# A change to a kernel

A Trainium2 kernel in raw Bass. Each change is traced through the code before it is run; then its result is given, and at the end why.

## The inputs

From the reference program:

~~~python
kernel_name = 'mk_flamingo_gated_d1_seqx_r8_f49a71'
~~~

The reference program's inputs, by name, type and shape:

~~~text
x: float32 [32, 64, 128]
ctx_1024: float32 [32, 64, 128]
g_xattn: float32 [1]
g_ffn: float32 [1]
L0_xattn_wq: float32 [128, 128]
L0_xattn_bq: float32 [128]
L0_xattn_wk: float32 [128, 128]
L0_xattn_bk: float32 [128]
L0_xattn_wv: float32 [128, 128]
L0_xattn_bv: float32 [128]
L0_xattn_wo: float32 [128, 128]
L0_xattn_bo: float32 [128]
L0_ffn_Wr: float32 [128, 8]
L0_ffn_br: float32 [8]
L0_ffn_Wg: float32 [8, 128, 512]
L0_ffn_Wu: float32 [8, 128, 512]
L0_ffn_Wd: float32 [8, 512, 128]
~~~

## The kernel

This version passes the check below. Parts that the changes do not touch are left out, as marked.

~~~python
from contextlib import ExitStack, contextmanager
import concourse.bass as bass
from concourse import mybir
ALU = mybir.AluOpType
ACT = mybir.ActivationFunctionType
AX = mybir.AxisListType
F32 = mybir.dt.float32
F16 = mybir.dt.float16
BF16 = mybir.dt.bfloat16
I32 = mybir.dt.int32
P = 128
NEG = -1.0e30
EPS = 1.0e-5
class LoopChain:
    def __init__(self, eng, chain, steps, turns):
        self.eng, self.chain, self.steps, self.turns = eng, chain, steps, turns
        self.snap = eng.snap
    @contextmanager
    def Fori(self, start, end):
        with self.eng.Fori(start, end) as i:
            self.chain.turn(i - start, self.steps)
            yield i
        self.chain.end(self.turns)
class Chain:
    def __init__(self, eng, sem):
        self.eng, self.sem, self.base, self.n, self.steps = eng, sem, 0, 0, 0
    def __call__(self, instruction):
        instruction.then_inc(self.sem, 1)
        self.n += 1
        self.eng.wait_ge(self.sem, self.base + self.n)
    def turn(self, i, steps):
        self.start, self.steps = self.n, steps
        self.base = self.eng.snap(i * steps)
    def end(self, turns):
        assert self.n - self.start == self.steps, (self.n - self.start, self.steps)
        self.base, self.n = 0, self.start + self.steps * turns
def flamingo_gated_block(nc, x, ctx_in, g_xattn, g_ffn, wq, bq, wk, bk, wv, bv, wo, bo, Wr, br, Wg, Wu, Wd, out):
    B, T, D = x.shape
    E, _, H = Wg.shape
    HEADS = 16
    HD = D // HEADS
    SCALE = HD ** -0.5
    N = B * T
    NT = N // P
    NQ = NT // 4
    RS4 = 4
    HC = H // P
    K = 2
    FT = (N * K) // P + E - 1
    TRASH = E * N
    XROWS = TRASH + (FT - N * K // P) * P
    R6 = 6
    XW = 2 * D + 2
    assert (T, D, HD, HC, NQ, E, FT) == (64, P, 8, 4, 4, 8, 39)
    x_t = x.rearrange("(t b) q c -> (b q) t c", b=2)
    c_t = ctx_in.rearrange("(t b) q c -> (b q) t c", b=2)
    out_t = out.rearrange("(t b) q c -> (b q) t c", b=2)
    with ExitStack() as ctx:
        def sb(name, shape, dt):
            return ctx.enter_context(nc.sbuf_tensor(name, shape, dt))
        def sem(name):
            return ctx.enter_context(nc.semaphore(name))
        def dram(name, shape, dt):
            return nc.dram_tensor(name, shape, dt, kind="Internal").ap()
# ... lines 65 to 67 left out
        X = sb("X", [P, NT, D], F32)
        C = sb("C", [P, NT, D], F32)
        XN = sb("XN", [P, 2, 4, D], F32)
        xT = sb("xT", [P, 2, 512], F32)
        cT = sb("cT", [P, 2, 512], F32)
        QKX = sb("QKX", [P, 2 * K * 4 * XW], F16)
        QK = QKX[:, 0:4096].rearrange("p (a n h t) -> p a n h t", a=2, n=2, h=2)
# ... lines 75 to 80 left out
        WO = sb("WO", [P, D], F32)
# ... lines 82 to 99 left out
        before = sb("before", [P, P], BF16)
        ones_b = sb("ones_b", [P, P], BF16)
        QE = sb("QE", [P, RS4, 8, 4, 64], F16)
        KS = sb("KS", [P, RS4, 4, P], F16)
        VB = sb("VB", [P, NT, HEADS, 36], F16)
        VW = HEADS * 36
        VR = sb("VR", [P, 4, VW], F16)
        VBf = VB[:, :, :, :].rearrange("p t h w -> p (t h w)")
        MX = sb("MX", [P, 2, 8, 2], F32)
        P32 = sb("P32", [P, 2, 512], F32)
        PH = sb("PH", [P, 2, 1024], F16)
        PL = sb("PL", [P, 2, 1024], F16)
        SM = sb("SM", [P, 8, 18], F32)
        RS = sb("RS", [P, 8, 2], F32)
        YA = VB[:, :, :, :].rearrange("p t h w -> p (t h w)")[:, 0:NT * K * D * 2].bitcast(F32)\
# ... lines 115 to 120 left out
        nt = sb("nt", [P, NT], F32)
        X2 = C
        O = sb("O", [P, 2, D], F32)
        OT = xT[:, 0, 0:2 * P].rearrange("p (a n) -> p a n", a=2)
# ... lines 125 to 128 left out
        XHL = [XHLa[:, 0], XHLa[:, 1], XHLb[:, 0], XHLb[:, 1]]
# ... lines 130 to 142 left out
        runs = sb("runs", [P, E], F32)
        gw = sb("gw", [P, NT, K], F32)
        cnt_i = sb("cnt_i", [1, E], I32)
        cnt_f = sb("cnt_f", [1, E], F32)
# ... lines 147 to 156 left out
        WS = sb("WS", [P, 2, 3, 512], F32)
        EW = 4 * H + 2 * D * HC
        WE = sb("WE", [P, E * EW], F16)
        XG = sb("XG", [P, R6, XW], F16)
        XGT = sb("XGT", [P, 2, 2, P], F16)
        QEf = QE[:, :, :, :, :].rearrange("p a r g t -> p (a r g t)").bitcast(F32)
        SG = QEf[:, 0:2 * H].rearrange("p (a n) -> p a n", a=2)
        HF = QEf[:, 2 * H:4 * H].rearrange("p (a n) -> p a n", a=2)
        HH = sb("HH", [P, 2, 2, H], F16)
        HT = sb("HT", [P, 2, 2, H], F16)
        YS = sb("YS", [P, R6, D], F32)
        bank = [ctx.enter_context(nc.psum_tensor(f"bank{i}", [P, 512], F32)) for i in range(8)]
        def down_half(e, k):
            w = WE[:, bass.ds(e * EW + 4 * H, 2 * D * HC)]
            return w.rearrange("p (h k n) -> p k h n", h=HC, k=2)[:, k]
        parts_k = parts[:, 0:4].rearrange("t c (d r g) k -> t r (c d) (g k)", r=4, g=4)
        parts_q = parts[:, 3:6].rearrange("t c (d r g) k -> t r (c d) (g k)", r=4, g=4)
        s_weights = sem("s_weights")
        s_x = [sem(f"s_x_in{i}") for i in range(NQ)]
        s_c = [sem(f"s_c_in{i}") for i in range(NQ)]
        s_pool = sem("s_pool")
        s_turns = sem("s_turns")
# ... lines 179 to 187 left out
        s_dve = sem("s_dve")
# ... lines 189 to 244 left out
        s_ysent = [sem(f"s_ysent{i}") for i in range(R6)]
        s_ya = [sem(f"s_ya{i}") for i in range(4)]
        s_pool_sum = sem("s_pool_sum")
        s_weighed = sem("s_weighed")
        s_fin = sem("s_fin")
        s_fin_pool = sem("s_fin_pool")
        s_out = sem("s_out")
        N_CONST = 14
        BATCHES = ((0, 1), (2, 3))
        N_W = 4 + 2 + 6
        block = ctx.enter_context(nc.Block())
        def experts(eng, ffn_step, bases=None):
            load = bases or (lambda first, n, turn: None)
            load(0, 2, 0)
            ffn_step(0, 0, 0, True, False, False)
            ffn_step(1, 1, 0, True, True, False)
            with eng.Fori(0, R6) as turn:
                i = eng.snap(turn * R6)
                load(i, R6 + 2, turn)
                for u in range(2, 2 + R6):
                    ffn_step(i + u, u, i, True, True, True)
            load(FT - 3, 3, R6)
            ffn_step(FT - 1, 2, R6 * R6, "last", True, True)
            ffn_step(FT, 3, R6 * R6, False, True, True)
            ffn_step(FT + 1, 4, R6 * R6, False, False, True)
        def attention(eng, lead, follow):
            def steps(t0, i):
                for u in range(4):
                    if not isinstance(t0, int) or t0 + u + 2 < NT:
                        lead(t0 + u + 2, (u + 2) % 4, i + (u + 2) // 4)
                    follow(t0 + u, u, i)
            lead(0, 0, 0)
            lead(1, 1, 0)
            steps(0, 0)
            with eng.Fori(1, NQ - 1) as i:
                steps(eng.snap(4 * i), i)
            steps(NT - 4, NQ - 1)
        def load_expert(eng, e, par):
            eng.dma_start(WS[:, par, 0, :], Wg[bass.ds(e, 1)].rearrange("o d h -> (o d) h")).then_inc(s_ws[par], 16)
            eng.dma_start(WS[:, par, 1, :], Wu[bass.ds(e, 1)].rearrange("o d h -> (o d) h")).then_inc(s_ws[par], 16)
            eng.dma_start(WS[:, par, 2, :].rearrange("p (c n) -> p c n", c=HC),
                          Wd[bass.ds(e, 1)].rearrange("o (c p) n -> p (o c) n", p=P)).then_inc(s_ws[par], 16)
        OCOL = 288
# ... lines 288 to 290 left out
        RKC = [8 * E, 0]
        def tiles(quarters):
            return slice(4 * quarters[0], 4 * quarters[-1] + 4)
        @block.sync
        def _(sp):
            for n, w in enumerate((wq, wk, wv, wo)):
                sp.dma_start(w_nat[:, n, :], w).then_inc(s_weights, 16)
            for t in range(NQ):
                sp.dma_start(X[:, 4 * t:4 * t + 4, :], x_t[:, 4 * t:4 * t + 4, :]).then_inc(s_x[t], 16)
            for t in range(NQ):
                sp.dma_start(C[:, 4 * t:4 * t + 4, :], c_t[:, 4 * t:4 * t + 4, :]).then_inc(s_c[t], 16)
            def write_parts(t, par):
                sp.wait_ge(s_lo, 3 * t + 2)
                for c, (q_half, k_half) in enumerate(((0, 0), (0, 1), (1, 0))):
                    for n, half in enumerate((q_half, k_half)):
                        sp.dma_start(parts[4 * t:4 * t + 4, 3 * (1 - n) + c].rearrange("t p k -> p t k"),
                                     QK[:, par, n, half, :].rearrange("p (t k) -> p t k", t=4)).then_inc(s_parts[par], 16)
            def load_stack(t, u):
                for r in range(4):
                    rows = slice(32 * r, 32 * r + 24)
                    sp.dma_start(QE[rows, u, :, r, :],
                                 parts_q[bass.ds(t, 1), r].rearrange("t p (a q) -> (t p) a q", q=64)).then_inc(s_stack[u], 16)
                sp.dma_start(KS[:, u, :, :].rearrange("p g k -> p (g k)"),
                             parts_k[bass.ds(t, 1)].rearrange("t r p k -> (t r) p k")).then_inc(s_stack[u], 16)
            sp.wait_ge(s_dconsts, 3)
            write_parts(0, 0)
            sp.wait_ge(s_parts[0], 96)
            for u in range(RS4):
                load_stack(u, u)
                if u + 1 < NQ:
                    write_parts(u + 1, (u + 1) % 2)
            for p_ in (0, 1):
                sp.wait_ge(s_parts[p_], 2 * 96)
            sp.wait_ge(s_consts, N_CONST)
            r_fill = routed.rearrange("(n p m) w -> n p m w", p=P, m=15)
            def fill_rows(n):
                sp.dma_start(r_fill[bass.ds(n, 1)].rearrange("o p m w -> (o p) m w"),
                             fill[:, :].unsqueeze(1).to_broadcast([P, 15, XW])).then_inc(s_fill, 16)
            with sp.Fori(0, NQ - 1) as i:
                for u in range(RS4):
                    sp.wait_ge(s_st[1], 4 * i + u + 1)
                    load_stack(4 * i + u + 4, u)
                    if u < 3:
                        fill_rows(3 * i + u)
            sp.wait_ge(s_fill, 16 * r_fill.shape[0])
            sp.wait_ge(s_sent, 16 * K * NT)
            sp.wait_ge(s_table, 2)
            def load_rows(j, u):
                row = sp.value_load(tile_row[0:1, bass.ds(j, 1)], min_val=0, max_val=XROWS - P)
                sp.dma_start(XG[:, u, :], routed[bass.ds(row, P), :]).then_inc(s_xg[u], 16)
            for j in range(R6):
                load_rows(j, j)
            with sp.Fori(1, 6) as i:
                for u in range(R6):
                    sp.wait_ge(s_ysent[u], i * 16)
                    load_rows(R6 * i + u, u)
            for u in range(FT - 6 * R6):
                sp.wait_ge(s_ysent[u], 6 * 16)
                load_rows(6 * R6 + u, u)
            for u in range(R6):
                sp.wait_ge(s_ysent[u], 16 * (7 if u < FT - 6 * R6 else 6))
            r_out = expert_out[0:N * K, :].rearrange("(t p k) n -> p t (k n)", p=P, k=K)
            for q in (0, 3, 1, 2):
                sp.dma_start(YA[:, 4 * q:4 * q + 4, :], r_out[:, 4 * q:4 * q + 4, :]).then_inc(s_ya[q], 16)
            for q in range(NQ):
                if q < NQ - 1:
                    sp.wait_ge(s_fin, q + 1)
                else:
                    sp.wait_ge(s_fin_pool, 1)
                sp.dma_start(out_t[:, 4 * q:4 * q + 4, :], X2[:, 4 * q:4 * q + 4, :]).then_inc(s_out, 16)
            sp.wait_ge(s_out, 16 * NQ)
        @block.gpsimd
        def _(pool):
            const = Chain(pool, s_consts)
            pool.memset(ident[:, :], 0.0).then_inc(s_pool, 1)
            pool.wait_ge(s_pool, 1)
            def diagonal(t):
                const(pool.affine_select(out=t[:, :], in_=t[:, :], compare_op=ALU.not_equal, fill=1.0,
                                         base=0, pattern=[[-1, P]], channel_multiplier=1))
            diagonal(ident)
            pool.memset(VB[:, :, :, :].rearrange("p t h w -> p (t h w)").bitcast(F32), 0.0)
            pool.memset(ident16[:, :], 0.0)
            pool.memset(identb[:, :], 0.0)
            pool.memset(mask_q[:, :], 0.0)
            pool.memset(shift_w[:, :, :], 0.0)
            pool.memset(shift_m[:, :, :], 0.0)
            pool.memset(before[:, :], 1.0)
            pool.memset(ones_b[:, :], 1.0)
            pool.memset(fill[:, :].bitcast(F32), 0.0).then_inc(s_pool, 1)
            pool.wait_ge(s_pool, 2)
            for t in (ident16, identb):
                diagonal(t)
            for r in (0, 1):
                m = mask_q[64 * r:64 * r + 64, :]
                const(pool.affine_select(out=m, in_=m, compare_op=ALU.is_ge, fill=NEG,
                                   base=0, pattern=[[-1, 64]], channel_multiplier=1))
            m = shift_w[0:64, :, :].rearrange("p v (b k) -> p (v b) k", b=2)
            const(pool.affine_select(out=m, in_=m, compare_op=ALU.is_ge, fill=NEG,
                               base=0, pattern=[[0, 16], [-1, 64]], channel_multiplier=1))
            m = shift_w[64:80, :, :].rearrange("p v (b k) -> p v b k", b=2)
            const(pool.affine_select(out=m, in_=m, compare_op=ALU.not_equal, fill=1.0,
                               base=0, pattern=[[-2, 8], [-1, 2], [0, 64]], channel_multiplier=1))
            m = shift_m[0:64, :, :].rearrange("p a (b k) -> p (a b) k", b=2)
            const(pool.affine_select(out=m, in_=m, compare_op=ALU.not_equal, fill=1.0,
                               base=0, pattern=[[0, 4], [-1, 64]], channel_multiplier=1))
            const(pool.affine_select(out=before[:, :], in_=before[:, :], compare_op=ALU.is_gt, fill=0.0,
                               base=0, pattern=[[1, P]], channel_multiplier=-1))
            const(pool.memset(VB[0:64, :, :, 8:9], 1.0))
            const(pool.memset(VB[64:P, :, :, 17:18], 1.0))
            const(pool.iota(eint[:, :], pattern=[[1, E]], channel_multiplier=0))
            const(pool.iota(jint[:, :], pattern=[[1, FT]], channel_multiplier=0))
            const(pool.memset(fill[:, 2 * D:XW].bitcast(I32), N * K))
            def low_halves(i, par):
                e = 2 * i + par
                pool.wait_ge(s_wh[par], i + 1)
                g_hi, u_lo = WE[:, bass.ds(e * EW, 2 * H)], WE[:, bass.ds(e * EW + 2 * H, 2 * H)]
                pool.tensor_tensor(u_lo, WS[:, par, 0:2, :].rearrange("p k n -> p (k n)"), g_hi, ALU.subtract)
                pool.tensor_tensor(down_half(e, 1),
                                   WS[:, par, 2, :].rearrange("p (h n) -> p h n", h=HC),
                                   down_half(e, 0),
                                   ALU.subtract).then_inc(s_wl[par], 1)
            def lead(t, u, i):
                pass
            def follow(t, u, i):
                if u % 2 and not (isinstance(t, int) and t == NT - 1):
                    low_halves(i, u // 2)
                    if not (isinstance(i, int) and i == NQ - 1):
                        pool.wait_ge(s_wl[u // 2], i + 1)
                        load_expert(pool, 2 * i + u // 2 + 2, u // 2)
# ... lines 420 to 423 left out
            ids = Chain(pool, s_ids)
            for q in range(NQ):
                ids(pool.iota(XHL[q][:, :, :, 2 * D:XW].bitcast(I32).rearrange("p k t o -> p k (t o)"),
                              pattern=[[1, K], [K * P, 4]], base=4 * K * P * q, channel_multiplier=K))
            attention(pool, lead, follow)
            pool.wait_ge(s_fill, 16 * 9)
            for n, quarters in enumerate(BATCHES):
                pool.wait_ge(s_pos, n + 1)
                for q in quarters:
                    pool.wait_ge(s_xhl, q + 1)
                    for k in range(K):
                        for j in range(4):
                            t = 4 * q + j
                            pool.indirect_dma_start(
                                out=routed[:, :], out_offset=bass.IndirectOffsetOnAxis(ap=pos[:, k, t:t + 1], axis=0),
                                in_=XHL[q][:, k, j, :], in_offset=None).then_inc(s_sent, 16)
            low_halves(NQ - 1, 1)
            last_row = pool.to_reg(N * K - 1)
            def scatter(j, u):
                pool.wait_ge(s_table, 2)
                pool.wait_ge(s_yev, j + 1)
                pool.sem_inc(s_turns, 1)
                pool.indirect_dma_start(
                    out=expert_out[:, :],
                    out_offset=bass.IndirectOffsetOnAxis(ap=XG[:, u, 2 * D:XW].bitcast(I32), axis=0),
                    in_=YS[:, u, :], in_offset=None,
                    bounds_check=last_row, oob_is_err=False).then_inc(s_ysent[u], 16)
# ... lines 451 to 455 left out
            sums = Chain(pool, s_pool_sum)
            quarter = slice(4 * (NQ - 1), 4 * NQ)
            for k in range(K):
                pool.wait_ge(s_weighed, k + 1)
                last = pool.tensor_tensor(X2[:, quarter, :], X2[:, quarter, :], YA[:, quarter, D * k:D * k + D], ALU.add)
                if k == 0:
                    sums(last)
            last.then_inc(s_fin_pool, 1)
        @block.scalar
        def _(act):
# ... lines 466 to 485 left out
            def rsqrt(v_ready, n, done, ts):
                act.wait_ge(v_ready, n)
                step(act.activation(lnv[:, ts], ve[:, ts], ACT.Ln))
                act.activation(r0[:, ts], lnv[:, ts], ACT.Exp, scale=-0.5).then_inc(done, 1)
            rsqrt(s_var, 1, s_rs, slice(0, NT))
            act.wait_ge(s_bias, 1)
            for t in range(NQ):
                par = t % 2
                act.wait_ge(s_tr, 2 * t + 1)
# ... lines 495 to 506 left out
                for b in (0, 1):
                    rows = slice(64 * b, 64 * b + 64)
                    v = act.activation(VB[rows, 4 * t:4 * t + 4, :, 9 * b:9 * b + 8],
                                       bank[6 + par][rows, :].rearrange("p (t h d) -> p t h d", t=4, d=HD), ACT.Copy)
                v.then_inc(s_hi, 1)
            def output_out(t, u):
                act.wait_ge(s_ot, t + 1)
                turned = bank[6][0:64, P:3 * P].rearrange("p (b r q) -> p r b q", b=2, r=2)
                for r in (0, 1):
                    last = act.activation(OT[64 * r:64 * r + 64, u % 2, :].rearrange("p (b q) -> p b q", b=2),
                                          turned[:, r], ACT.Copy)
                last.then_inc(s_otev, 1)
            def normed_out(q):
                act.wait_ge(s_x2t, q + 1)
                act.activation(XN2T[:, q % 2, :], xt_bank[q][:, :], ACT.Copy).then_inc(s_x2ev, 1)
            def weights_high(i, par):
                act.wait_ge(s_ws[par], 48 * (i + 1))
                act.activation(WE[:, bass.ds((2 * i + par) * EW, 2 * H)],
                               WS[:, par, 0:2, :].rearrange("p k n -> p (k n)"), ACT.Copy)
                act.activation(down_half(2 * i + par, 0),
                               WS[:, par, 2, :].rearrange("p (h n) -> p h n", h=HC), ACT.Copy).then_inc(s_wh[par], 1)
            def values(t, u):
                act.activation(VR[:, u, :], VBf[:, bass.ds(t * VW, VW)], ACT.Copy)
            def shift(u):
                act.activation(shift_m[64:80, u % 2, :], bank[6][0:16, 0:P], ACT.Copy, scale=-1.0).then_inc(s_shift, 1)
            def lead(t, u, i):
                if isinstance(t, int) and t == 1:
                    act.wait_ge(s_mt, 1)
                    shift(0)
                    act.wait_ge(s_lo, 3 * NQ)
                    values(0, 0)
            def follow(t, u, i):
                end = t if isinstance(t, int) else 2
                later = end > 0
                if end == NT - 2:
                    normed_out(1)
                for gp in (0, 1):
                    act.wait_ge(s_st[gp], t + 1)
                    if later:
                        act.wait_ge(s_pl[gp], t)
                    act.activation(P32[:, gp, :], bank[2 + gp][:, :], ACT.Exp).then_inc(s_exp[gp], 1)
                    act.wait_ge(s_exp[gp], t + 1)
                    act.activation(PH[:, u % 2, 512 * gp:512 * gp + 512], P32[:, gp, :], ACT.Copy).then_inc(s_ph[gp], 1)
                    if gp == 0 and end >= 2:
                        output_out(t - 2, u)
                if not (isinstance(t, int) and t == NT - 1):
                    shift(u + 1)
                    values(t + 1, (u + 1) % 4)
                if u % 2 and end != NT - 1:
                    weights_high(i, u // 2)
                if end == NT - 4:
                    rsqrt(s_rv, 1, s_rrs, tiles(BATCHES[0]))
                if end == NT - 3:
                    normed_out(0)
            attention(act, lead, follow)
            output_out(NT - 2, 0)
            output_out(NT - 1, 1)
            rsqrt(s_rv, 2, s_rrs, tiles(BATCHES[1]))
            weights_high(NQ - 1, 1)
            act.wait_ge(s_gin, 1)
            act.activation(m2[:, tiles(BATCHES[0])], m2[:, tiles(BATCHES[0])], ACT.Exp).then_inc(s_gexp, 1)
            for q in BATCHES[1]:
                normed_out(q)
            act.wait_ge(s_gin, 2)
            act.activation(m2[:, tiles(BATCHES[1])], m2[:, tiles(BATCHES[1])], ACT.Exp).then_inc(s_gexp, 1)
            def silu(s, p):
                act.wait_ge(s_gu, s + 1)
                act.activation(SG[:, p, :], bank[p][:, :], ACT.Silu).then_inc(s_silu, 1)
            def high(s, p):
                act.wait_ge(s_h, s + 1)
                act.activation(HH[:, p, 0, :], HF[:, p, :], ACT.Copy).then_inc(s_hh, 1)
            def hidden_out(p, k):
                return act.activation(HT[:, p, k, :], bank[4 + p][:, :].bitcast(F16)[:, H * k:H * k + H], ACT.Copy)
            def ffn_step(s, u, i, gu, th, dn):
                if gu:
                    silu(s, u % 2)
                if th:
                    act.wait_ge(s_ht, s + 1)
                    hidden_out((u + 1) % 2, 0)
                if gu:
                    high(s, u % 2)
                if th:
                    hidden_out((u + 1) % 2, 1).then_inc(s_htev, 1)
            experts(act, ffn_step)
            for q in (NQ - 1, NQ - 2):
                act.wait_ge(s_ya[q], 16)
                for k in range(K):
                    for t in range(4 * q, 4 * q + 4):
                        part = YA[:, t, D * k:D * k + D]
                        last = act.activation(part, part, ACT.Copy, scale=gw[:, t, k:k + 1])
                    last.then_inc(s_weighed, 1)
        @block.tensor
        def _(pe):
            def mm(o, a, b, start, stop=False):
                return pe.matmul(o, a, b, start=start, stop=stop, skip_group_check=True)
            pe.wait_ge(s_consts, 1)
            pe.wait_ge(s_weights, 16 * N_W)
            for n in range(4):
                tr = pe.transpose(bank[n][:, 0:P], w_nat[:, n, :], ident[:, :])
            tr.then_inc(s_wt, 1)
            pe.wait_ge(s_wperm, 1)
            pe.transpose(bank[4][:, 0:P], woP[:, :], ident[:, :]).then_inc(s_wt, 1)
            pe.wait_ge(s_wperm, 2)
            for n in (0, 1):
                pe.transpose(bank[6][:, n:n + 1], b_row[:, n, :], ident[0:1, 0:1])
            pe.wait_ge(s_wev, 4)
            mm(bank[5][:, 0:P], bvb[:, :], woT[:, :], True, True).then_inc(s_wt, 1)
            pe.wait_ge(s_wev, 5)
            pe.wait_ge(s_bias, 1)
            for t in range(NQ):
                par = t % 2
                pe.wait_ge(s_c[t], 16)
                pe.wait_ge(s_trev, 2 * t)
                for j in range(4):
                    tr = pe.transpose(bank[1][:, P * j:P * j + P], C[:, 4 * t + j, :], ident[:, :])
                tr.then_inc(s_tr, 1)
                pe.wait_ge(s_xn, t + 1)
                for j in range(4):
                    tr = pe.transpose(bank[0][:, P * j:P * j + P], XN[:, par, j, :], ident[:, :])
                tr.then_inc(s_tr, 1)
                if t >= 2:
                    pe.wait_ge(s_lo, 3 * (t - 1))
                pe.wait_ge(s_trev, 2 * t + 1)
                mm(bank[4 + par][:, :], wkT[:, :], cT[:, par, :], True, True).then_inc(s_qkv, 1)
                pe.wait_ge(s_trev, 2 * t + 2)
                mm(bank[2 + par][:, :], wqT[:, :], xT[:, par, :], True, True).then_inc(s_qkv, 1)
                for j in range(4):
                    v = mm(bank[6 + par][:, P * j:P * j + P], cT[:, par, P * j:P * j + P], wvT[:, :], j == 0, True)
                v.then_inc(s_qkv, 1)
            pe.wait_ge(s_consts, N_CONST)
            def turn_output(t, u):
                for b in (0, 1):
                    at = P + P * b
                    tr = pe.transpose(bank[6][0:64, at:at + P], O[:, u % 2, 64 * b:64 * b + 64], ident[:, :])
                tr.then_inc(s_ot, 1)
            def project(t, u):
                pe.wait_ge(s_otev, t + 1)
                mm(bank[4 + u % 2][:, OCOL:OCOL + P], OT[:, u % 2, :], WO[:, :], True, True).then_inc(s_op, 1)
            def turn_normed(q):
                pe.wait_ge(s_xn2, q + 1)
                if q == 1:
                    pe.wait_ge(s_x2ev, q)
                for j in range(4):
                    tr = pe.transpose(xt_bank[q][:, P * j:P * j + P], XN2[:, 4 * q + j, :], ident[:, :])
                tr.then_inc(s_x2t, 1)
            def route(n, q):
                pe.wait_ge(s_x2ev, q + 1 if n else BATCHES[n][-1] + 1)
                for j in range(4):
                    at = E * (4 * (q % 2) + j)
                    lgm = mm(lg_bank[n][:, at:at + E], XN2T[:, q % 2, P * j:P * j + P], wr_sb[:, :], at == 0, True)
                lgm.then_inc(s_lg, 1)
            def count(n):
                pe.wait_ge(s_oh, n + 1)
                ts = tiles(BATCHES[n])
                end = ts.stop + (ts.stop == NT)
                at = lambda t: RKC[n] + E * (t - ts.start)
                mm(rk_bank[n][:, at(ts.start):at(ts.stop)], before[:, :], ohb[:, ts, :].rearrange("p t e -> p (t e)"), n == 1)
                for i in range(end - 1):
                    first = max(i + 1, ts.start)
                    rk = mm(rk_bank[n][:, at(first):at(end)], ones_b[:, :],
                            ohb[:, i, :].unsqueeze(1).to_broadcast([P, end - first, E]), False, True)
                rk.then_inc(s_rk, 1)
            def max_rows(u):
                pe.transpose(bank[6][0:16, 0:P], MX[:, u % 2, :, :].rearrange("p v b -> p (v b)"), ident[:, :])\
                  .then_inc(s_mt, 1)
            def lead(t, u, i):
# ... lines 673 to 676 left out
                for b in (0, 1):
                    toks = slice(64 * b, 64 * b + 64)
                    mm(bank[b][:, :], identb[:, :], mask_q[:, :].unsqueeze(1).to_broadcast([P, 8, 64]), True)
                    for rp in (0, 1):
# ... lines 681 to 686 left out
                if isinstance(t, int) and t == 1:
                    pe.wait_ge(s_lo, 3 * (NQ - 1))
                    max_rows(0)
            def products(t, u):
# ... lines 691 to 702 left out
            def follow(t, u, i):
                pe.wait_ge(s_shift, t + 1)
                end = t if isinstance(t, int) else 2
                if end == NT - 2:
                    pe.wait_ge(s_max, NT)
# ... lines 708 to 711 left out
                if end == 0:
                    pe.wait_ge(s_lo, 3 * NQ)
                for gp in (0, 1):
                    if gp == 1 and end >= 2:
# ... lines 716 to 723 left out
                    for g2 in (0, 1):
                        for b in (0, 1):
                            toks = slice(64 * b, 64 * b + 64)
                            st = mm(bank[2 + gp][64 * b:64 * b + 64, 256 * g2:256 * g2 + 256],
                                    KS[:, u, 2 * gp + g2, toks],
# ... lines 729 to 754 left out
            def rows_in(u, i, done):
                pe.wait_ge(s_xg[u % R6], arrived[u // R6])
                for k in (0, 1):
                    tr = pe.transpose(bank[6][:, :].bitcast(F16)[:, P * k:P * k + P], XG[:, u % R6, P * k:P * k + P],
                                      ident16[:, :])
                tr.then_inc(done, 1)
            arrived = {}
            base = {}
            def load_bases(first, n, turn):
                for ahead in (0, 1):
                    count = 16 * (turn + 1 + ahead)
                    arrived[ahead] = count if isinstance(turn, int) else pe.snap(count)
                _, values = nc.values_load_multi_w_load_instructions(
                    tile_base[0:1, bass.ds(first, n)], engines=(mybir.EngineType.PE,), min_val=0, max_val=(E - 1) * EW,
                    skip_runtime_bounds_check_because="the table holds min(expert, E - 1) * EW")
                base.update(enumerate(values))
            def gate_up(s, u):
                p = u % 2
                pe.wait_ge(s_xtev, s + 1)
                for n, (half, w) in enumerate(((0, 0), (0, 1), (1, 0))):
                    for gu in (0, 1):
                        g = mm(bank[2 * gu + p][:, :], XGT[:, p, half, :],
                               WE[:, bass.ds(base[u] + (2 * H * w + H * gu), H)], n == 0, n == 2)
                g.then_inc(s_gu, 1)
            def hidden_rows(s, u):
                p = u % 2
                pe.wait_ge(s_hl, s + 2)
                for k in (0, 1):
                    for hc in range(HC):
                        at = H * k + P * hc
                        tr = pe.transpose(bank[4 + p][:, :].bitcast(F16)[:, at:at + P], HH[:, p, k, P * hc:P * hc + P],
                                          ident16[:, :])
                tr.then_inc(s_ht, 1)
            def down(s, u):
                p = u % 2
                pe.wait_ge(s_htev, s + 3)
                for hc in range(HC):
                    at = base[u] + (4 * H + 2 * D * hc)
                    mm(bank[7][:, 0:256], HT[:, p, 0, P * hc:P * hc + P], WE[:, bass.ds(at, 2 * D)], hc == 0)
                    y = mm(bank[7][:, 0:P], HT[:, p, 1, P * hc:P * hc + P], WE[:, bass.ds(at, D)], False, hc == HC - 1)
                y.then_inc(s_y, 1)
            def ffn_step(s, u, i, gu, th, dn):
                if gu:
                    gate_up(s, u)
                if gu and gu != "last":
                    rows_in(u + 1, i, s_xt)
                if th:
                    hidden_rows(s - 1, u - 1)
                if dn and not th:
                    pe.wait_ge(s_yev, FT - 1)
                if dn:
                    down(s - 2, u - 2)
# ... lines 807 to 813 left out
        def _(dve):
# ... lines 815 to 819 left out
            def norm_stats(src, q):
                for t in range(4 * q, 4 * q + 4):
                    last = dve.bn_stats(stats[:, t, :], src[:, t, :])
                step(last)
            def norm_var(ts, ready):
                for t in range(ts.start, ts.stop):
                    last = dve.bn_aggr(mv[:, t, :], stats[:, t, :])
                step(last)
                dve.tensor_scalar(ve[:, ts], mv[:, ts, 1], EPS, None, ALU.add).then_inc(ready, 1)
            def norm_scale(ts, estimate, n):
                dve.wait_ge(estimate, n)
                step(dve.tensor_tensor(nt[:, ts], r0[:, ts], r0[:, ts], ALU.mult))
                step(dve.tensor_tensor(nt[:, ts], nt[:, ts], ve[:, ts], ALU.mult))
                step(dve.tensor_scalar(nt[:, ts], nt[:, ts], -0.5, 1.5, ALU.mult, ALU.add))
                step(dve.tensor_tensor(nt[:, ts], nt[:, ts], r0[:, ts], ALU.mult))
            def norm_apply(dst, src, q, done):
                for j in range(4):
                    t = 4 * q + j
                    last = dve.tensor_scalar(dst[:, j, :], src[:, t, :], mv[:, t, 0:1], nt[:, t:t + 1],
                                             ALU.subtract, ALU.mult)
                last.then_inc(done, 1)
            dve.wait_ge(s_weights, 16 * N_W)
            dve.tensor_copy(woP[:, :].rearrange("o (r g d) -> o r g d", r=2, d=HD),
                            w_nat[:, 3, :].rearrange("o (g r d) -> o r g d", r=2, d=HD)).then_inc(s_wperm, 1)
            for n, scale in enumerate((SCALE, 1.0)):
                dve.tensor_scalar(b_row[:, n, :].rearrange("o (d r g) -> o g r d", d=HD, r=4),
                                  b_nat[:, n, :].rearrange("o (g r d) -> o g r d", d=HD, r=4), scale, None, ALU.mult)
            dve.tensor_scalar(bvb[:, :], ones_f[:, :], bv_c[:, 0:1], None, ALU.mult).then_inc(s_wperm, 1)
            for t in range(NQ):
                dve.wait_ge(s_x[t], 16)
                norm_stats(X, t)
            norm_var(slice(0, NT), s_var)
            dve.wait_ge(s_wt, 3)
            dve.tensor_copy(b_col[:, :], bank[6][:, 0:2])
            dve.tensor_tensor(bias_row[:, :], bank[5][:, 0:P], bo_b[:, :], ALU.add).then_inc(s_bias, 1)
            dve.wait_ge(s_bias, 1)
            norm_scale(slice(0, NT), s_rs, 1)
            norm_apply(XN[:, 0, :, :], X, 0, s_xn)
            dve.memset(QE[:, :, :, :, :].rearrange("p a r g t -> p (a r g t)").bitcast(F32), 0.0).then_inc(s_dconsts, 1)
            dve.memset(KS[:, :, :, :].rearrange("p a g t -> p (a g t)").bitcast(F32), 0.0).then_inc(s_dconsts, 1)
            norm_apply(XN[:, 1, :, :], X, 1, s_xn)
            def low(t):
                par = t % 2
                for i, n in enumerate((1, 0)):
                    dve.wait_ge(s_hi, 3 * t + i + 1)
                    dve.scalar_tensor_tensor(out=QK[:, par, n, 1, :], in0=bank[2 + 2 * n + par][:, :],
                                             scalar=b_col[:, n:n + 1], in1=QK[:, par, n, 0, :],
                                             op0=ALU.add, op1=ALU.subtract).then_inc(s_lo, 1)
                dve.wait_ge(s_hi, 3 * t + 3)
                dve.wait_ge(s_consts, N_CONST)
                for b in (0, 1):
                    rows = slice(64 * b, 64 * b + 64)
                    last = dve.tensor_tensor(VB[rows, 4 * t:4 * t + 4, :, 18 + 9 * b:26 + 9 * b],
                                             bank[6 + par][rows, :].rearrange("p (t h d) -> p t h d", t=4, d=HD),
                                             VB[rows, 4 * t:4 * t + 4, :, 9 * b:9 * b + 8], ALU.subtract)
                last.then_inc(s_lo, 1)
            low(0)
            norm_apply(XN[:, 0, :, :], X, 2, s_xn)
            low(1)
            norm_apply(XN[:, 1, :, :], X, 3, s_xn)
            dve.wait_ge(s_xn, NQ)
            low(2)
            dve.wait_ge(s_tanh, 1)
            step(dve.tensor_scalar(bias_row[:, :], bias_row[:, :], tg[:, 0:1], None, ALU.mult))
            step(dve.tensor_tensor(X[:, :, :], X[:, :, :], bias_row[:, :].unsqueeze(1).to_broadcast([P, NT, D]), ALU.add))
            low(3)
            dve.tensor_copy(jrow[:, :], jint[:, :])
            dve.tensor_scalar(tie[:, :], eint[:, :], -1.0, float(E), ALU.mult, ALU.add)
            step(dve.tensor_scalar(ebase[:, :], eint[:, :], float(N), None, ALU.mult))
            X2f, Xf = (v[:, :, :].rearrange("p t n -> p (t n)") for v in (X2, X))
            statsf = stats[:, :, :].rearrange("p t n -> p (t n)")
            def after_attention(t, u):
                dve.wait_ge(s_op, t + 1)
                at = bass.ds(t * P, P)
                dve.scalar_tensor_tensor(out=X2f[:, at], in0=bank[4 + u % 2][:, OCOL:OCOL + P],
                                         scalar=tg[:, 0:1], in1=Xf[:, at], op0=ALU.mult, op1=ALU.add).then_inc(s_x2, 1)
                dve.wait_ge(s_x2, t + 1)
                dve.bn_stats(statsf[:, bass.ds(t * 6, 6)], X2f[:, at]).then_inc(s_stats, 1)
            def first_of(oh, vals, top, ts):
                n = ts.stop - ts.start
                b = lambda v: v[:, ts].unsqueeze(2).to_broadcast([P, n, E])
                step(dve.tensor_reduce(top[:, ts], vals[:, ts, :], AX.X, ALU.max))
                step(dve.tensor_tensor(oh[:, ts, :], vals[:, ts, :], b(top), ALU.is_equal))
                step(dve.tensor_tensor(oh[:, ts, :], oh[:, ts, :], tie[:, :].unsqueeze(1).to_broadcast([P, n, E]), ALU.mult))
                step(dve.tensor_reduce(tm[:, ts], oh[:, ts, :], AX.X, ALU.max))
                step(dve.tensor_tensor(oh[:, ts, :], oh[:, ts, :], b(tm), ALU.is_equal))
            def expert_rows(q):
                t4 = tiles((q,))
                step(dve.tensor_copy(XHL[q][:, 0, :, 0:D], XN2[:, t4, :]))
                step(dve.tensor_tensor(XHL[q][:, 0, :, D:2 * D], XN2[:, t4, :], XHL[q][:, 0, :, 0:D], ALU.subtract))
                dve.tensor_copy(XHL[q][:, 1, :, 0:2 * D], XHL[q][:, 0, :, 0:2 * D]).then_inc(s_xhl, 1)
            def choose(n):
                ts = tiles(BATCHES[n])
                nt_ = ts.stop - ts.start
                dve.wait_ge(s_lg, BATCHES[n][-1] + 1)
                step(dve.tensor_tensor(lg[:, ts, :], lg_bank[n][:, 0:E * nt_].rearrange("p (t e) -> p t e", e=E),
                                       br_b[:, :].unsqueeze(1).to_broadcast([P, nt_, E]), ALU.add))
                first_of(oh1, lg, m1, ts)
                step(dve.scalar_tensor_tensor(out=le[:, ts, :], in0=oh1[:, ts, :], scalar=NEG, in1=lg[:, ts, :],
                                              op0=ALU.mult, op1=ALU.add))
                first_of(oh2, le, m2, ts)
                dve.tensor_tensor(ohb[:, ts, :], oh1[:, ts, :], oh2[:, ts, :], ALU.add).then_inc(s_oh, 1)
                dve.tensor_tensor(m2[:, ts], m2[:, ts], m1[:, ts], ALU.subtract).then_inc(s_gin, 1)
            def places(n):
                ts = tiles(BATCHES[n])
                nt_ = ts.stop - ts.start
                dve.wait_ge(s_rk, n + 1)
                step(dve.tensor_tensor(rank[:, ts, :], rk_bank[n][:, RKC[n]:RKC[n] + E * nt_].rearrange("p (t e) -> p t e", e=E),
                                       ebase[:, :].unsqueeze(1).to_broadcast([P, nt_, E]), ALU.add))
                for k, o in enumerate((oh1, oh2)):
                    step(dve.tensor_tensor(le[:, ts, :], o[:, ts, :], rank[:, ts, :], ALU.mult))
                    step(dve.tensor_reduce(posf[:, k, ts], le[:, ts, :], AX.X, ALU.add))
                if ts.stop == NT:
                    step(dve.tensor_copy(runs[:, :], rk_bank[n][:, E * nt_:E * nt_ + E]))
                dve.tensor_copy(pos[:, :, ts], posf[:, :, ts]).then_inc(s_pos, 1)
            def gate_weights(n):
                ts = tiles(BATCHES[n])
                dve.wait_ge(s_gexp, n + 1)
                step(dve.tensor_scalar(m1[:, ts], m2[:, ts], 1.0, None, ALU.add))
                step(dve.reciprocal(m1[:, ts], m1[:, ts]))
                step(dve.tensor_scalar(gw[:, ts, 0], m1[:, ts], tg[:, 1:2], None, ALU.mult))
                step(dve.tensor_tensor(gw[:, ts, 1], m2[:, ts], gw[:, ts, 0], ALU.mult))
            def lead(t, u, i):
                for b in (0, 1):
                    dve.wait_ge(s_sc[b], t + 1)
                    last = dve.tensor_reduce(MX[:, u % 2, :, b], bank[b][:, :].rearrange("p (v k) -> p v k", k=64),
                                             AX.X, ALU.max)
                last.then_inc(s_max, 1)
            def normalise(t, u):
                dve.wait_ge(s_pv, t + 1)
                pv = bank[4 + u % 2][:, 0:288].rearrange("p (v w) -> p v w", w=36)
                step(dve.tensor_reduce(SM[:, :, :], pv.rearrange("p v (k w) -> p v w k", k=2), AX.X, ALU.add))
                sm = SM[:, :, :].rearrange("p v (b w) -> p v b w", b=2)
                step(dve.reciprocal(RS[:, :, :], sm[:, :, :, 8]))
                dve.tensor_tensor(O[:, u % 2, :].rearrange("p (b v d) -> p v b d", b=2, d=HD),
                                  sm[:, :, :, 0:8], RS[:, :, :].unsqueeze(3).to_broadcast([P, 8, 2, HD]),
                                  ALU.mult).then_inc(s_o, 1)
            def follow(t, u, i):
                end = t if isinstance(t, int) else 2
                if end == NT - 4:
                    dve.wait_ge(s_stats, tiles(BATCHES[0]).stop)
                    norm_var(tiles(BATCHES[0]), s_rv)
                if end == NT - 3:
                    norm_scale(tiles(BATCHES[0]), s_rrs, 1)
                    norm_apply(XN2[:, 0:4, :], X2, 0, s_xn2)
                if end == NT - 1:
                    dve.wait_ge(s_xn2, 2)
                    expert_rows(0)
                for gp in (0, 1):
                    half = slice(512 * gp, 512 * gp + 512)
                    dve.wait_ge(s_ph[gp], t + 1)
                    dve.tensor_tensor(PL[:, u % 2, half], P32[:, gp, :], PH[:, u % 2, half], ALU.subtract).then_inc(s_pl[gp], 1)
# ... lines 972 to 977 left out
                if end == NT - 3:
                    norm_apply(XN2[:, 4:8, :], X2, 1, s_xn2)
                if end == NT - 2:
                    choose(0)
# ... lines 982 to 984 left out
            dve.wait_ge(s_o, NT - 1)
            normalise(NT - 1, 1)
            after_attention(NT - 2, 0)
            after_attention(NT - 1, 1)
            dve.wait_ge(s_stats, NT)
            norm_var(tiles(BATCHES[1]), s_rv)
            expert_rows(1)
            norm_scale(tiles(BATCHES[1]), s_rrs, 2)
            for q in BATCHES[1]:
                norm_apply(XN2[:, 4 * q:4 * q + 4, :], X2, q, s_xn2)
            dve.wait_ge(s_xn2, NQ)
            dve.wait_ge(s_ids, NQ)
            expert_rows(2)
            expert_rows(3)
            choose(1)
            places(1)
            gate_weights(0)
            gate_weights(1)
            one = lambda v: v[0:1, :]
            step(dve.tensor_scalar(cnt_i[:, :], one(runs), float(P - 1), None, ALU.add))
            step(dve.tensor_scalar(cnt_i[:, :], cnt_i[:, :], 7, None, ALU.logical_shift_right))
            step(dve.tensor_copy(cnt_f[:, :], cnt_i[:, :]))
            step(dve.tensor_tensor_scan(tiles_to[:, :], ones_f[0:1, 0:E], cnt_f[:, :], 0.0, ALU.mult, ALU.add))
            jb = jrow[:, :].unsqueeze(2).to_broadcast([1, FT, E])
            eb = lambda v: v[:, :].unsqueeze(1).to_broadcast([1, FT, E])
            step(dve.tensor_tensor(jge[:, :, :], jb, eb(tiles_to), ALU.is_ge))
            step(dve.tensor_reduce(jex[:, :], jge[:, :, :], AX.X, ALU.add))
            step(dve.tensor_tensor(jge[:, :, :], jge[:, :, :], eb(cnt_f), ALU.mult))
            step(dve.tensor_reduce(jbk[:, :], jge[:, :, :], AX.X, ALU.add))
            step(dve.tensor_tensor(jbk[:, :], jrow[:, :], jbk[:, :], ALU.subtract))
            step(dve.tensor_scalar(jbk[:, :], jbk[:, :], float(P), None, ALU.mult))
            dve.scalar_tensor_tensor(out=tile_row[:, 0:FT], in0=jex[:, :], scalar=float(N), in1=jbk[:, :],
                                     op0=ALU.mult, op1=ALU.add).then_inc(s_table, 1)
            dve.tensor_scalar(tile_base[:, 0:FT], jex[:, :], float(E - 1), float(EW), ALU.min, ALU.mult).then_inc(s_table, 1)
            def rows_out(u):
                dve.tensor_copy(XGT[:, u % 2, :, :].rearrange("p k n -> p (k n)"), bank[6][:, :].bitcast(F16)[:, 0:256])\
                   .then_inc(s_xtev, 1)
            def ffn_step(s, u, i, gu, th, dn):
                p = u % 2
                if gu and gu != "last":
                    dve.wait_ge(s_xt, s + 1)
                    rows_out(u + 1)
                if gu:
                    dve.wait_ge(s_silu, s + 1)
                    dve.tensor_tensor(HF[:, p, :], SG[:, p, :], bank[2 + p][:, :], ALU.mult).then_inc(s_h, 1)
                if dn:
                    dve.wait_ge(s_y, s + 1)
                    dve.tensor_reduce(YS[:, (u - 2) % R6, :], bank[7][:, 0:2 * P].rearrange("p (k n) -> p n k", k=2),
                                      AX.X, ALU.add).then_inc(s_yev, 1)
                if gu:
                    dve.wait_ge(s_hh, s + 1)
                    dve.tensor_tensor(HH[:, p, 1, :], HF[:, p, :], HH[:, p, 0, :], ALU.subtract).then_inc(s_hl, 1)
            dve.wait_ge(s_xt0, 1)
            rows_out(0)
            experts(dve, ffn_step)
            for q in range(NQ - 2):
                dve.wait_ge(s_ya[q], 16)
                for k in range(K):
                    for t in range(4 * q, 4 * q + 4):
                        last = dve.scalar_tensor_tensor(out=X2[:, t, :], in0=YA[:, t, D * k:D * k + D],
                                                        scalar=gw[:, t, k:k + 1], in1=X2[:, t, :],
                                                        op0=ALU.mult, op1=ALU.add)
                    if k == 0:
                        step(last)
                last.then_inc(s_fin, 1)
            quarter = slice(4 * (NQ - 2), 4 * (NQ - 1))
            for k in range(K):
                dve.wait_ge(s_weighed, K + k + 1)
                last = dve.tensor_tensor(X2[:, quarter, :], X2[:, quarter, :], YA[:, quarter, D * k:D * k + D], ALU.add)
                if k == 0:
                    step(last)
            last.then_inc(s_fin, 1)
_INS = ['x', 'ctx_1024', 'g_xattn', 'g_ffn', 'L0_xattn_wq', 'L0_xattn_bq', 'L0_xattn_wk', 'L0_xattn_bk', 'L0_xattn_wv',
        'L0_xattn_bv', 'L0_xattn_wo', 'L0_xattn_bo', 'L0_ffn_Wr', 'L0_ffn_br', 'L0_ffn_Wg', 'L0_ffn_Wu', 'L0_ffn_Wd']
def kernel(**inputs):
    import numpy as _np
    import concourse.bacc as _bacc
    from concourse import mybir as _mybir
    from concourse.bass_utils import run_bass_kernel_spmd as _run
    nc = _bacc.Bacc("TRN2", target_bir_lowering=False, num_devices=1)
    arrays, args = {}, []
    for name in _INS:
        a = _np.ascontiguousarray(inputs[name])
        arrays[f"in_{name}_dram"] = a
        args.append(nc.dram_tensor(f"in_{name}_dram", a.shape, _mybir.dt.from_np(a.dtype), kind="ExternalInput").ap())
    shape = inputs["x"].shape
    out = nc.dram_tensor("out_0_dram", shape, _mybir.dt.float32, kind="ExternalOutput").ap()
    flamingo_gated_block(nc, *args, out)
    r = _run(nc, [arrays], core_ids=[0])
    return r.results[0]["out_0_dram"]
~~~

## The check

Each version is built for the chip and then run in the instruction-level simulator with its race detector on. The run must end, and the outputs must be finite and agree with the reference within bounds. A version can fail by a data race, a semaphore race, a deadlock, NaN or inf, wrong values, a read of memory that it has not written, or a refusal by the build. The simulator fills memory that was never written with NaN and refuses most reads of bytes that still belong to an earlier tile.

## Change 1, to the kernel above

~~~diff
--- before.py
+++ after.py
@@ -352,11 +352,11 @@
             r_out = expert_out[0:N * K, :].rearrange("(t p k) n -> p t (k n)", p=P, k=K)
             for q in (0, 3, 1, 2):
                 sp.dma_start(YA[:, 4 * q:4 * q + 4, :], r_out[:, 4 * q:4 * q + 4, :]).then_inc(s_ya[q], 16)
-            for q in range(NQ):
-                if q < NQ - 1:
+            for q in (0, 1, 3, 2):
+                if q == NQ - 1:
+                    sp.wait_ge(s_fin_pool, 1)
+                else:
                     sp.wait_ge(s_fin, q + 1)
-                else:
-                    sp.wait_ge(s_fin_pool, 1)
                 sp.dma_start(out_t[:, 4 * q:4 * q + 4, :], X2[:, 4 * q:4 * q + 4, :]).then_inc(s_out, 16)
             sp.wait_ge(s_out, 16 * NQ)
         @block.gpsimd
@@ -588,9 +588,9 @@
                 if th:
                     hidden_out((u + 1) % 2, 1).then_inc(s_htev, 1)
             experts(act, ffn_step)
-            for q in (NQ - 1, NQ - 2):
+            for q, choices in ((NQ - 1, (0, 1)), (NQ - 2, (1,))):
                 act.wait_ge(s_ya[q], 16)
-                for k in range(K):
+                for k in choices:
                     for t in range(4 * q, 4 * q + 4):
                         part = YA[:, t, D * k:D * k + D]
                         last = act.activation(part, part, ACT.Copy, scale=gw[:, t, k:k + 1])
@@ -1037,16 +1037,23 @@
             dve.wait_ge(s_xt0, 1)
             rows_out(0)
             experts(dve, ffn_step)
+            def add_weighed(q, k):
+                for t in range(4 * q, 4 * q + 4):
+                    last = dve.scalar_tensor_tensor(out=X2[:, t, :], in0=YA[:, t, D * k:D * k + D],
+                                                    scalar=gw[:, t, k:k + 1], in1=X2[:, t, :],
+                                                    op0=ALU.mult, op1=ALU.add)
+                return last
             for q in range(NQ - 2):
                 dve.wait_ge(s_ya[q], 16)
-                for k in range(K):
-                    for t in range(4 * q, 4 * q + 4):
-                        last = dve.scalar_tensor_tensor(out=X2[:, t, :], in0=YA[:, t, D * k:D * k + D],
-                                                        scalar=gw[:, t, k:k + 1], in1=X2[:, t, :],
-                                                        op0=ALU.mult, op1=ALU.add)
-                    if k == 0:
-                        step(last)
-                last.then_inc(s_fin, 1)
+                step(add_weighed(q, 0))
+                add_weighed(q, 1).then_inc(s_fin, 1)
+            q = NQ - 2
+            dve.wait_ge(s_ya[q], 16)
+            step(add_weighed(q, 0))
+            dve.wait_ge(s_weighed, K + 1)
+            quarter = slice(4 * q, 4 * q + 4)
+            last = dve.tensor_tensor(X2[:, quarter, :], X2[:, quarter, :], YA[:, quarter, D:2 * D], ALU.add)
+            last.then_inc(s_fin, 1)
             quarter = slice(4 * (NQ - 2), 4 * (NQ - 1))
             for k in range(K):
                 dve.wait_ge(s_weighed, K + k + 1)
~~~

### Trace

**Step 1. The hunks.**
- Sync: the output loop order becomes (0, 1, 3, 2). It touches X2, `s_fin`, `s_fin_pool`, `s_out`.
- Scalar: the weighing loop covers quarter 3 with k = 0, 1 and quarter 2 with k = 1 only. It touches YA, `gw`, `s_ya`, `s_weighed`.
- Vector: a helper `add_weighed(q, k)` replaces the inner loops for q = 0, 1. New lines handle quarter 2 with a fused k = 0 add and a plain k = 1 add. The hunk ends on unchanged context, `quarter = slice(4 * (NQ - 2), 4 * (NQ - 1))`, `for k in range(K):`, `dve.wait_ge(s_weighed, K + k + 1)`. It touches X2, YA, `gw`, `s_ya`, `s_weighed`, `s_fin`.

**Step 2. Sync order.** With NQ = 4 the waits become `s_fin` >= 1, `s_fin` >= 2, `s_fin_pool` >= 1, `s_fin` >= 3. Quarter 3 is sent on the pool's signal and quarter 2 on the third `s_fin` count. Four DMAs add 16 each, so `sp.wait_ge(s_out, 16 * NQ)` asks for 64 and gets 64 if every DMA is issued. The reorder itself closes.

**Step 3. Scalar counts.** Quarter 3 yields two increments of `s_weighed`, one per k, to 1 and 2. Quarter 2 yields one, to 3. Before the change the second trip gave two, so the total was 4. The total is now 3. Pool waits `s_weighed` >= 1 and >= 2, both still belonging to quarter 3, so the pool's sums keep their meaning and `s_fin_pool` reaches 1.

**Step 4. Do Scalar and Vector collide on YA quarter 2?** Scalar writes `YA[:, t, D * k:D * k + D]` for k = 1, t = 8..11, which is columns 128..255. Vector's `add_weighed(2, 0)` reads columns 0..127 of the same tiles. These are disjoint bytes. Vector reads columns 128..255 only after `dve.wait_ge(s_weighed, K + 1)`, which is 3. The increment to 3 is on the last of Scalar's four activations; the PSUM page of the Trainium skill states that ScalarE's queue is strict FIFO and that engine-attached updates fire on completion. Both engines wait for `s_ya[2]` >= 16, the full DMA increment. No collision appears here.

**Step 5. Helper for q = 0, 1.** `step(add_weighed(q, 0))` issues four fused adds on tiles 4q..4q+3 and waits on the last. Then `add_weighed(q, 1)` reads the same X2 tiles and increments `s_fin`. The values are x2 + gw0·y0 + gw1·y1, exactly as before. Operands are SBUF tiles with a [P, 1] scalar, the form VectorE accepted in the removed lines. `s_fin` becomes 1, then 2. The definition of `step` is in left-out lines, but its uses in the printed code place it as the wait between dependent Vector operations. The names `quarter` and `last` are assigned before use. This part closes.

**Step 6. New quarter 2 lines.** `step(add_weighed(q, 0))` makes X2[:, 8:12] = x2 + gw0·y0 and waits. After `s_weighed` >= 3, the plain add brings in the already weighted y1. The increment is `last.then_inc(s_fin, 1)`, so `s_fin` reaches 3 on completion. There is no wait after that instruction. Quarter 2 holds the finished result at this point.

**Step 7. What follows on Vector?** The hunk removed the loop `for q in range(NQ - 2)` body but kept the old quarter 2 block as context. No minus sign stands before `quarter = slice(4 * (NQ - 2), 4 * (NQ - 1))` or the loop below it, and the kernel's remaining lines, beyond the hunk, are `last = dve.tensor_tensor(X2[:, quarter, :], X2[:, quarter, :], YA[:, quarter, D * k:D * k + D], ALU.add)`, `if k == 0: step(last)` and `last.then_inc(s_fin, 1)`. So quarter 2 is processed twice.

**Step 8. Old block, k = 0.** The wait is `s_weighed` >= K + 0 + 1 = 3, already met by the wait in the new lines. The add therefore issues directly behind the new k = 1 add. It reads X2[:, 8:12], which that add has just written, and writes the same bytes. Does anything order the pair? The only increment on the first is to `s_fin`, and Vector never waits on `s_fin`. The Vector page of the Trainium skill warns that program order, and the drain between operations, does not make a same-engine read-after-write safe; a semaphore is needed. The pair is unordered on every schedule. Elsewhere on Vector the k = 0 and k = 1 adds on one quarter are separated by `step`, which shows what is missing here.

**Step 9. Is there a second unordered pair?** Sync, after `s_fin` >= 3, issues the DMA that reads X2[:, 8:12] for the output. That count is delivered by the new k = 1 add. The old k = 0 add, which follows it, writes X2[:, 8:12] with no wait on `s_out` and no signal that Sync awaits. The DMA read and that Vector write are unordered too. On a late DMA the output would also carry an extra unweighted y0, since columns 0..127 of quarter 2 are no longer scaled.

**Step 10. Old block, k = 1.** After `step(last)` for k = 0, Vector waits for `s_weighed` >= K + 1 + 1 = 4. Step 3 set the total at 3, and Scalar has no other printed increment of it. Vector then waits for ever. That is a certain hang as well, but it comes one instruction after the unordered add of step 8 has run, and a stop is only evident once all other work, including the output DMA, has drained.

**Step 11. Weighing.** The leftover block yields three faults: an unordered Vector read-after-write on X2 quarter 2, an unordered DMA read against a Vector write of the same bytes, and a wait for 4 on a semaphore that ends at 3. The first two are met before the third, and the first holds on every schedule. Both accesses of the first pair are plain SBUF accesses, within the race detector's reach. The forecast is a data race, with the hang as the alternative if the races were only reported after the run ends.

Verdict before the run: it fails with a data race (chance of passing: 2 in 100).

### Result

The version failed with a data race.

~~~text
RaceCondition: Single-core race (core 0)
READ(C) without proper synchronization with prior op WRITE(C) which is DVE instruction #519, but this READ is only synchronized with DVE instructions through #518.
Prior Instruction I-3987 : DVE TensorTensor wait:S[s_weighed]>=3 out=[dt.float32@C_set+1024:[[2048, 128], [1, 512]]] in=[dt.float32@C_set+1024:[[2048, 128], [1, 512]], dt.float32@VB_set+2176:[[4608, 128], [256, 4], [1, 128]]] op=AluOpType.add  update:S[s_fin]++1
Current Instruction I-3989 : DVE TensorTensor wait:S[s_weighed]>=3 out=[dt.float32@C_set+1024:[[2048, 128], [1, 512]]] in=[dt.float32@C_set+1024:[[2048, 128], [1, 512]], dt.float32@VB_set+2048:[[4608, 128], [256, 4], [1, 128]]] op=AluOpType.add  update:S[s_dve]++1
~~~

## Trying a fix

Step 8 found it: I-3987 is the new k = 1 add, DVE #519, updating `s_fin`; I-3989 is the leftover k = 0 add, ordered only through #518. The repair must remove the whole leftover block, since a wait alone would keep `y0` unscaled and added twice.

~~~diff
--- before.py
+++ after.py
@@ -1055,11 +1055,4 @@
             last = dve.tensor_tensor(X2[:, quarter, :], X2[:, quarter, :], YA[:, quarter, D:2 * D], ALU.add)
             last.then_inc(s_fin, 1)
-            quarter = slice(4 * (NQ - 2), 4 * (NQ - 1))
-            for k in range(K):
-                dve.wait_ge(s_weighed, K + k + 1)
-                last = dve.tensor_tensor(X2[:, quarter, :], X2[:, quarter, :], YA[:, quarter, D * k:D * k + D], ALU.add)
-                if k == 0:
-                    step(last)
-            last.then_inc(s_fin, 1)
 _INS = ['x', 'ctx_1024', 'g_xattn', 'g_ffn', 'L0_xattn_wq', 'L0_xattn_bq', 'L0_xattn_wk', 'L0_xattn_bk', 'L0_xattn_wv',
         'L0_xattn_bv', 'L0_xattn_wo', 'L0_xattn_bo', 'L0_ffn_Wr', 'L0_ffn_br', 'L0_ffn_Wg', 'L0_ffn_Wu', 'L0_ffn_Wd']
~~~

With the block gone, quarter 2 gets one fused add and one plain add, separated by `step`. Nothing writes X2 after `s_fin` reaches 3, and no wait asks `s_weighed` for 4. Scalar supplies 3, Sync asks `s_fin` for 3 and receives 3. Both engines touch different columns of YA until the count of 3. A small risk remains in left-out lines, such as the definition of `step`, which is used here as before. Chance of passing: 96 in 100.

The patched version passed the check.

The run confirms that removing the whole block clears the report and that the counts close; the patched version was not run on a chip. The patch cures the fault and gives up nothing of the change. Three phrases need correcting: "one fused add" is four instructions, one for each tile, "added twice" means one weighted and one raw `y0`, and "Nothing writes X2 after `s_fin` reaches 3" holds for quarters 0, 1 and 2 only, since the pool's adds to quarter 3 may come later.

## Why change 1 failed

The deciding rule, in the message and on the Vector page of the Trainium skill, is that same-engine order alone does not make a read-after-write safe. Before the change this block alone added the expert outputs to quarter 2, with `step(last)` between its adds.

A run on a chip would fail regardless of this pair's timing (not run): the block adds unweighted y0, then waits for `s_weighed` >= 4 while the printed increments end at 3. Neither run shows whether this pair itself would read stale data there.

The trace in hindsight. The forecast of a data race was right, and step 8 decided it: the message names exactly that pair. The counts of steps 2, 3 and 6 hold. Step 5 rested on the left-out definition of `step`; the `s_dve` update on I-3989 fits its reading. The unordered output DMA of step 9 and the wait for 4 of step 10 were not shown by the failing run; both come from the same block, and the patched version has neither.

To carry over. When a code block is rewritten in place, check which old lines remain as unchanged context after it: recount every semaphore they wait on, and check that each of their accesses is ordered against every conflicting access to the same bytes that the new lines make or, as with the output DMA here, release.
